# A change to a kernel

A Trainium2 kernel in raw Bass. Each change is traced through the code before it is run; then its result is given, and at the end why.

## The inputs

The reference program's inputs, by name, type and shape:

~~~text
x: float32 [16, 64, 512]
ctx_4096: float32 [16, 64, 512]
pos_BxS2: int32 [16, 64]
mask_BxSxS2_ik0: int32 [16, 64, 64]
L0_xattn_Wq: float32 [512, 4096]
L0_xattn_bq: float32 [4096]
L0_xattn_Wkv: float32 [512, 2048]
L0_xattn_bkv: float32 [2048]
L0_xattn_Wo: float32 [4096, 512]
L0_xattn_bo: float32 [512]
L0_ffn_W_base: float32 [512, 512]
L0_ffn_b_base: float32 [512]
L0_ffn_W_gate: float32 [8, 512]
L0_ffn_W_thr: float32 [1, 512]
L0_ffn_b_thr: float32 [1]
L0_ffn_A: float32 [8, 16, 512]
L0_ffn_B: float32 [8, 512, 16]
L1_xattn_Wq: float32 [512, 4096]
L1_xattn_Wk: float32 [512, 1024]
L1_xattn_Wv: float32 [512, 1024]
L1_xattn_Wo: float32 [4096, 512]
L1_ffn_W_res: float32 [16, 512]
L1_ffn_W_pre: float32 [4, 512]
L1_ffn_W_post: float32 [4, 512]
L1_ffn_H_res_base: float32 [4, 4]
L1_ffn_H_pre_base: float32 [4]
L1_ffn_H_post_base: float32 [4]
L1_ffn_gate: float32 [1]
L1_ffn_W_branch: float32 [128, 128]
~~~

## The kernel

This version passes the check below. Parts that the changes do not touch are left out, as marked.

~~~python
from contextlib import ExitStack
import numpy as np
import concourse.bass as bass
from concourse import mybir
ALU = mybir.AluOpType
ACT = mybir.ActivationFunctionType
AX = mybir.AxisListType
F32 = mybir.dt.float32
F32R = mybir.dt.float32r
I32 = mybir.dt.int32
U8 = mybir.dt.uint8
P = 128
B, S = 16, 64
D = 512
NT = B * S
TILES = NT // P
HALF = NT // 2
HT = TILES // 2
HB = B // 2
KC = D // P
GROUPS, GH, DH = 8, 4, 128
PAIRS = HB // 2
EXPERTS, RANK = 8, 16
STREAMS, CH = 4, 128
MAX_POS = 512
SCALE = 1.0 / float(np.sqrt(np.float32(DH)))
MASKED = float(np.float32(-1e9) * np.sqrt(np.float32(DH)))
LN_EPS = 1e-5
RMS_EPS = 1.1920929e-07
TAU = 0.1
DVE_TILES, ACT_TILES = 4, 3
SEGMENTS, ROUNDS, ROUND = 3, 4, 4
START_LEVELS, SEGMENT_LEVELS = 5, 3 + 6 * ROUNDS * ROUND
RING = 6
FFN0_SET = GROUPS
L1_SET = GROUPS + 1
def bass_two_layers(nc, x_in_ap, ctx_t, pos, mask, wq0, bqkv0, wkv0, wo0, bo0, wbase_t, bbase, gates_t,
                    b_thr, a_t, b_mat, wq1, wk1, wv1, wo1, mix_t, mix_base, gate, w_branch, tables, out):
    with ExitStack() as ctx:
        def sb(name, shape, dt=F32):
            return ctx.enter_context(nc.sbuf_tensor(name, shape, dt))
        def sem(name):
            return ctx.enter_context(nc.semaphore(name))
# ... lines 44 to 60 left out
        o_hi = sb("o_hi", [P, GH, HALF], F32R)
# ... lines 62 to 65 left out
        cos = sb("cos", [P, NT])
        sin = sb("sin", [P, NT])
# ... lines 68 to 84 left out
        ring = ctx.enter_context(nc.psum_tensor("ring", [P, RING, 512], F32))
        scores = ctx.enter_context(nc.psum_tensor("scores", [P, 2, 512], F32))
# ... lines 87 to 99 left out
        pos_order, onehot_ready, tables_ready = sem("pos_order"), sem("onehot_ready"), sem("tables_ready")
        tables_hi_done, tables_lo_done = sem("tables_hi_done"), sem("tables_lo_done")
        tables_out, mask_done = sem("tables_out"), sem("mask_done")
# ... lines 103 to 108 left out
        gate_exp_in, gate_exp_out, gate_wide, gate_wide_t, hw_ready, ffn_sum, ffn_added = [
            sem(n) for n in ("gate_exp_in", "gate_exp_out", "gate_wide", "gate_wide_t", "hw_ready", "ffn_sum", "ffn_added")]
# ... lines 111 to 120 left out
        att = [{n: sem(f"{n}{layer}") for n in (
            "scores_ready",
            "masked",
            "row_max",
            "shifted",
            "exp_done",
# ... lines 127 to 145 left out
        )} for layer in range(2)]
        def layer_of(a):
            return 1 if a is att[1] else 0
        def bank(s, j):
            return ring[:, (15 * (s % 2) + j) % RING, :]
        def tok(t):
            return slice(t * P, (t + 1) * P)
        def half(h):
            return slice(h * HALF, (h + 1) * HALF)
        def qk_done(a):
            return a["qk_out"] if layer_of(a) else a["qk_read"]
# ... lines 157 to 160 left out
        def by_seq(ap):
            return ap.rearrange("p (b s) -> p b s", s=S)
        def o_view(o, b):
            return o[:, :, tok(b)].rearrange("p h (b q) -> p b h q", b=2)
        tables_raw = probs[:].rearrange("p a b k -> p (a b k)")
        tables_hi, tables_lo = (w[:].rearrange("p h n -> p (h n)")[:, 0:KC * 2 * P] for w in (wo_hi, wo_lo))
        def one_hots(c):
            return (o_hi, o_lo)[c // 2][:, 2 * (c % 2):2 * (c % 2) + 2, :].rearrange("p a n -> p (a n)")
        table_bank = [ring[:, b, :] for b in (3, 4, 5, 1)]
        z_nat_of = [q, rot, q, rot, q, wo_raw, wq_raw, wo_raw]
        Z, T, K = (rot[:, 2, i * P:(i + 1) * P].rearrange("p (t i j) -> p t i j", i=STREAMS, j=STREAMS) for i in range(3))
        lse = rot[:, 3, 0:2 * TILES * STREAMS].rearrange("p (a t n) -> p a t n", a=2, n=STREAMS)
        fac = rot[:, 3, 64:64 + 2 * TILES * STREAMS].rearrange("p (a t n) -> p a t n", a=2, n=STREAMS)
        red = rot[:, 3, 128:128 + 2 * TILES * STREAMS].rearrange("p (a t n) -> p a t n", a=2, n=STREAMS)
        pool_terms = [rot[:, 0:2, :], probs[:].rearrange("p a b k -> p a (b k)")]
        def mix_term(i, j):
            return (cos, sin)[j // 2][:, half(j % 2)] if i % 2 else q[:, j, :]
        mix_bank = [ring[:, b, :] for b in (5, 0)]
        sum_bank = [ring[:, b, :] for b in (4, 5, 2)]
        def levels_done(c):
            return c * (2 * SEGMENT_LEVELS) + 2 * START_LEVELS
        def halves(ap, h):
            return ap[:, h * HT:(h + 1) * HT]
        def over_rows(ap):
            return ap.unsqueeze(2).broadcast_to([P, HT, STREAMS, STREAMS])
        def over_cols(ap):
            return ap.unsqueeze(3).broadcast_to([P, HT, STREAMS, STREAMS])
        def turned(ap):
            return ap.rearrange("p t i j -> p t j i")
# ... lines 190 to 199 left out
            def qkv_loads(layer):
                return ((wq_raw, wq_of[layer], D, wq_in, wq_lo_done),
                        (wk_raw, wk_of[layer], DH, wk_in, wk_lo_done),
                        (wv_raw, wv_of[layer], DH, wv_in, wv_lo_done))
            def load_w(raw, src, width, arrived, split, g, split_sets):
                if split_sets is not None:
                    sp.wait_ge(split, split_sets)
                sp.dma_start(raw[:], src[:, :, bass.ds(g * width, width)]).then_inc(arrived, 16)
            def load_qkv(layer, g, split_sets):
                for load in qkv_loads(layer):
                    load_w(*load, g, split_sets)
            def load_qk_bias(g):
                sp.dma_start(qk_bias[:], bqkv0[:, bass.ds(g * (GH + 2), GH + 1)]).then_inc(qk_bias_in, 16)
            def load_v_bias(g):
                sp.dma_start(v_bias[:], bqkv0[:, bass.ds(g * (GH + 2) + GH, 2)]).then_inc(v_bias_in, 16)
            def load_wo(layer, g):
                sp.dma_start(wo_raw[:], wo_of[layer][:, bass.ds(g, 1), :, :].rearrange("p a h n -> p (a h) n")).then_inc(wo_in, 16)
# ... lines 217 to 272 left out
        def _(pe):
            def split_product(dst, hi_a, lo_a, hi_b, lo_b, stop=True):
                n = len(hi_a)
                for c in range(n):
                    pe.matmul(dst, hi_a[c], hi_b[c], start=(c == 0), stop=False)
                    pe.matmul(dst, hi_a[c], lo_b[c], start=False, stop=False)
                    last = pe.matmul(dst, lo_a[c], hi_b[c], start=False, stop=stop and c == n - 1)
                return last
            def chunks(w, cols=slice(0, DH)):
                return [w[:, c, cols] for c in range(w.shape[1])]
            def norm_turn(m, tiles=range(HT)):
                for t in tiles:
                    pe.wait_ge(z_nat_ready, HT * m + t + 1)
                    if HT * m + t >= 2:
                        pe.wait_ge(z_split, HT * m + t - 1)
                    dst = scores[:, t % 2, :]
                    for c in range(KC):
                        last = pe.transpose(dst[:, tok(c)], z_nat_of[m][:, t, tok(c)], ident[:])
                    last.then_inc(zt_ready, 1)
            def project_qk(a, h, dst_of, new_set=None, previous=None, prologue=False):
                if new_set is not None and not prologue:
                    pe.wait_ge(wq_hi_done, new_set + 1)
                    pe.wait_ge(wq_lo_done, new_set + 1)
                for i in range(GH):
                    if prologue and i < GH - 1:
                        pe.wait_ge(wq_hi_part, (GH - 1) * layer_of(a) + i + 1)
                        pe.wait_ge(wq_lo_part, (GH - 1) * layer_of(a) + i + 1)
                    elif prologue:
                        pe.wait_ge(wq_hi_done, new_set + 1)
                        pe.wait_ge(wq_lo_done, new_set + 1)
                    if previous is not None and i >= 1:
                        pe.wait_ge(a["o_split"], previous + i)
                    split_product(dst_of(1 + i), chunks(wq_hi, tok(i)), chunks(wq_lo, tok(i)),
                                  chunks(z_hi, half(h)), chunks(z_lo, half(h))).then_inc(a["qk_ready"], 1)
                if prologue and layer_of(a):
                    norm_turn(5, (0, 1))
                if new_set is not None:
                    pe.wait_ge(wk_hi_done, new_set + 1)
                    pe.wait_ge(wk_lo_done, new_set + 1)
                    pe.wait_ge(ctx_lo_done, 1)
                if previous is not None:
                    pe.wait_ge(a["o_split"], previous + GH)
                split_product(dst_of(1 + GH), chunks(wk_hi), chunks(wk_lo),
                              chunks(ctx_hi, half(h)), chunks(ctx_lo, half(h))).then_inc(a["qk_ready"], 1)
            def project_out(a, dst_of, tiles=range(HT)):
                for i in tiles:
                    split_product(dst_of(7 + i), chunks(o_hi, tok(i)), chunks(o_lo, tok(i)),
                                  chunks(wo_hi, slice(0, D)), chunks(wo_lo, slice(0, D))).then_inc(a["op_ready"], 1)
            def step(a, g, h, first=False, last=False):
                s = g * 2 + h
                n = g + L1_SET * layer_of(a)
                def make_scores():
                    pe.wait_ge(qk_done(a), s * 5 + 5)
                    if first:
                        pe.wait_ge(z_split, HT * (4 * layer_of(a) + 2))
                    else:
                        pe.wait_ge(a["pt_split"], s * 4)
                    for hp in range(2):
                        for b in range(HB):
                            width = 2 * S if b < HB - 1 else S
                            mm = pe.matmul(scores[:, hp, b * S:b * S + width],
                                           q_by_seq[:, b, 2 * hp:2 * hp + 2, :].rearrange("p h s -> p (h s)"),
                                           k[:, b * S:b * S + width], start=True, stop=True)
                        mm.then_inc(a["scores_ready"], 1)
                if not first:
                    make_scores()
                if h == 0:
                    pe.wait_ge(wv_hi_done, n + 1)
                    pe.wait_ge(wv_lo_done, n + 1)
                if first:
                    pe.wait_ge(a["qk_read"], 3)
                elif not (isinstance(s, int) and s == 1):
                    pe.wait_ge(a["o_added"], s * 4 - 4)
                split_product(bank(h, 0), chunks(wv_hi), chunks(wv_lo),
                              chunks(ctx_hi, half(h)), chunks(ctx_lo, half(h))).then_inc(a["vt_ready"], 1)
                if first:
                    make_scores()
                    if not layer_of(a):
                        pe.wait_ge(tables_out, 4)
                        pe.wait_ge(ctx_lo_done, 2)
                if last:
                    pe.wait_ge(a["o_split"], s * 4)
                    pe.wait_ge(wo_hi_done, g + GROUPS * layer_of(a) + 1)
                    pe.wait_ge(wo_lo_done, g + GROUPS * layer_of(a) + 1)
                    project_out(a, lambda j: bank(h, j))
                else:
                    project_qk(a, 1 - h, lambda j: bank(h, j), new_set=(n + 1 if h else None),
                               previous=(None if first else s * 4 - 4))
                for hp in range(2):
                    pe.wait_ge(a["probs_ready"], s * 2 + hp + 1)
                    for b in range(PAIRS):
                        mm = pe.transpose(scores[:, hp, tok(b)],
                                          probs[:, hp, 2 * b:2 * b + 2, :].rearrange("p b k -> p (b k)"), ident[:])
                    mm.then_inc(a["pt_ready"], 1)
                pe.wait_ge(a["vt_out"], s + 1)
                for b in range(PAIRS):
                    mm = pe.transpose(bank(h, 6)[:, tok(b)], v_t[:, tok(b)], ident[:])
                mm.then_inc(a["vtr_ready"], 1)
                if not first and not last:
                    pe.wait_ge(a["o_split"], s * 4)
                    if h:
                        n_wo = g + GROUPS * layer_of(a)
                        pe.wait_ge(wo_hi_done, n_wo + 1)
                        pe.wait_ge(wo_lo_done, n_wo + 1)
                    pe.wait_ge(a["qk_read"], s * 5 + 5 + GH)
                    project_out(a, lambda j: bank(h, j), (0, 1))
                if not last:
                    pe.wait_ge(a["qk_read"], s * 5 + 10)
                pe.wait_ge(a["v_split"], s + 1)
                for b in range(PAIRS):
                    if b % 2 == 0:
                        pe.wait_ge(a["pt_split"], s * 4 + b + 2)
                    if b >= 2 and not first:
                        pe.wait_ge(a["o_added"], s * 4 - 4 + b - 1)
                    dst = bank(h, 11 + b)
                    pe.matmul(dst, v_hi[:, b, :], probs_t_hi[:, b, :, :], start=True, stop=False)
                    pe.matmul(dst, v_hi[:, b, :], probs_t_lo[:, b % 2, :, :], start=False, stop=False)
                    pe.matmul(dst, v_lo[:, b, :], probs_t_hi[:, b, :, :], start=False, stop=True).then_inc(a["pv_ready"], 1)
                    if b == 1 and not first and not last:
                        project_out(a, lambda j: bank(h, j), (2, 3))
            def look_up_tables():
                pe.wait_ge(att[0]["qk_read"], GH)
                pe.wait_ge(tables_lo_done, 1)
                for c in range(KC):
                    pe.wait_ge(onehot_ready, c + 1)
                    for i, dst in enumerate(table_bank):
                        cols = slice((2 * c + i // 2) * P, (2 * c + i // 2 + 1) * P)
                        pe.matmul(dst, tables_hi[:, cols], one_hots(c)[:, half(i % 2)], start=(c == 0), stop=False)
                        mm = pe.matmul(dst, tables_lo[:, cols], one_hots(c)[:, half(i % 2)], start=False, stop=(c == KC - 1))
                mm.then_inc(tables_ready, 1)
            def attention(layer):
                a = att[layer]
                if not layer:
                    norm_turn(0)
                pe.wait_ge(z_split, HT * (4 * layer + 1))
                project_qk(a, 0, lambda j: bank(1, j), new_set=L1_SET * layer, prologue=True)
                if layer:
                    norm_turn(5, (2, 3))
                else:
                    norm_turn(1)
                    look_up_tables()
                pe.wait_ge(zeros_made, 2)
                step(a, 0, 0, first=True)
                step(a, 0, 1)
                with pe.Fori(1, GROUPS - 1) as g:
                    step(a, g, 0)
                    step(a, g, 1)
                step(a, GROUPS - 1, 0)
                step(a, GROUPS - 1, 1, last=True)
                m = 4 * layer + 2
                norm_turn(m, (0, 1))
                pe.wait_ge(a["o_split"], 8 * GROUPS)
                pe.wait_ge(a["o_added"], 8 * GROUPS - 4)
                project_out(a, lambda j: bank(0, j), (0, 1))
                norm_turn(m, (2, 3))
                project_out(a, lambda j: bank(0, j), (2, 3))
            pe.wait_ge(ident_made, 2)
            attention(0)
            base_bank = [ring[:, b, :] for b in (4, 5, 0, 1)]
            for h in range(2):
                def base(tiles):
                    for t in tiles:
                        if h:
                            pe.wait_ge(ffn_added, t + 1)
                        mm = split_product(base_bank[t], chunks(z_hi, tok(HT * h + t)), chunks(z_lo, tok(HT * h + t)),
                                           chunks(wq_hi, slice(0, D)), chunks(wq_lo, slice(0, D)), stop=False)
                    return mm
                pe.wait_ge(z_split, HT * (3 + h))
                if h == 0:
                    pe.wait_ge(wk_lo_done, FFN0_SET + 1)
                    pe.wait_ge(wv_lo_done, FFN0_SET + 1)
                    pe.wait_ge(att[0]["o_added"], 8 * GROUPS - 1)
                else:
                    pe.wait_ge(hw_ready, 1)
# ... lines 447 to 452 left out
                if h == 0:
                    pe.wait_ge(att[0]["o_added"], 8 * GROUPS)
                base((0, 1))
                pe.wait_ge(ffn_hg_out, 2 * h + 2)
                for t in range(HT):
                    mm = pe.transpose(ring[:, 3, tok(t)], v_t[:, tok(t)], ident[:])
                mm.then_inc(gate_cols, 1)
                norm_turn(3 + h, (0, 1))
                base((2, 3)).then_inc(base_done, 1)
                pe.wait_ge(gate_wide, h + 1)
                for t in range(HT):
                    mm = pe.transpose(ring[:, 2, tok(t)], gate_wide_sb[:, t, :], ident[:])
                mm.then_inc(gate_wide_t, 1)
                norm_turn(3 + h, (2, 3))
                pe.wait_ge(hw_ready, h + 1)
                pe.wait_ge(wo_in, 16 * (FFN0_SET + 1))
                for t in range(HT):
                    pe.matmul(base_bank[t], rot[:, 0, tok(t)], wo_raw[:, 0, :], start=False, stop=True)\
                        .then_inc(ffn_sum, 1)
            pe.wait_ge(ffn_added, TILES)
            attention(1)
            for h in range(2):
                if h:
                    norm_turn(7)
                pe.wait_ge(z_split, HT * (7 + h))
                if h == 0:
# ... lines 479 to 481 left out
                pe.wait_ge(mix_out, h + 1)
                pe.wait_ge(att[1]["o_added"], 8 * GROUPS - 3 + h)
                for t in range(HT):
                    mm = pe.transpose(ring[:, 1 + h, tok(t)], (k, v_t)[h][:, tok(t)], ident[:])
                mm.then_inc(mix_cols, 1)
            for h in range(2):
                pe.wait_ge(pre_sum, 3 * h + 3)
                for t in range(HT):
                    mm = pe.transpose(ring[:, 2 + h, tok(t)], rot[:, h, tok(t)], ident[:])
                mm.then_inc(pre_t_ready, 1)
                pe.wait_ge(pre_t_out, h + 1)
                pe.wait_ge(wk_in, 16 * (L1_SET + GROUPS + 1))
                for t in range(HT):
                    mm = pe.matmul(ring[:, h, tok(t)], cos[:, tok(HT * h + t)], wk_raw[:, 0, :], start=True, stop=True)
                mm.then_inc(y_ready, 1)
            for i in range(ACT_TILES):
                for j in range(STREAMS):
# ... lines 499 to 502 left out
        def _(act):
            def norm_root(m):
                act.wait_ge(var_ready, m + 1)
                act.activation(rstd[:], rstd[:], ACT.Sqrt).then_inc(std_ready, 1)
            def norm_hi(m):
                for t in range(HT):
                    act.wait_ge(zt_ready, HT * m + t + 1)
                    act.activation(z_hi[:, :, tok(HT * (m % 2) + t)],
                                   scores[:, t % 2, :].rearrange("p (c n) -> p c n", c=KC), ACT.Copy)\
                        .then_inc(z_hi_ready, 1)
            def split_wq_hi_parts(loads):
                act.wait_ge(wq_in, loads * 16)
                for i in range(GH):
                    act.activation(wq_hi[:, :, tok(i)], wq_raw[:, :, tok(i)], ACT.Copy)\
                        .then_inc(wq_hi_done if i == GH - 1 else wq_hi_part, 1)
            def split_hi(raw, hi, arrived, loads, done):
                act.wait_ge(arrived, loads * 16)
                act.activation(hi[:], raw[:], ACT.Copy).then_inc(done, 1)
            def copy_qk(a, g, idx, parity):
                act.wait_ge(qk_bias_in, g * 16 + 16)
                for i in range(5):
                    act.wait_ge(a["qk_ready"], idx + i + 1)
                    src = bank(parity, 1 + i)
                    if i < GH:
                        act.activation(q_by_seq[:, :, i, :], by_seq(src), ACT.Identity, bias=qk_bias[:, i:i + 1])\
                            .then_inc(a["qk_read"], 1)
                    else:
                        act.activation(k[:], src, ACT.Identity, bias=qk_bias[:, GH:GH + 1]).then_inc(a["qk_read"], 1)
            def step(a, g, h, last=False):
                s = g * 2 + h
                n = g + L1_SET * layer_of(a)
                n_wo = g + GROUPS * layer_of(a)
                for hp in range(2):
                    act.wait_ge(a["shifted"], s * 2 + hp + 1)
                    act.activation(probs[:, hp], probs[:, hp], ACT.Exp, scale=SCALE).then_inc(a["exp_done"], 1)
                act.wait_ge(a["vt_ready"], s + 1)
                if layer_of(a):
                    act.activation(v_t[:], bank(h, 0), ACT.Copy).then_inc(a["vt_out"], 1)
                else:
                    act.wait_ge(v_bias_in, g * 16 + 16)
                    act.activation(v_t[:], bank(h, 0), ACT.Identity, bias=v_bias[:, 1:2]).then_inc(a["vt_out"], 1)
                if last and not layer_of(a):
                    split_hi(wq_raw, wq_hi, wq_in, FFN0_SET + 1, wq_hi_done)
                    split_hi(wk_raw, wk_hi, wk_in, FFN0_SET + 1, wk_hi_done)
                if last:
                    split_hi(wv_raw, wv_hi, wv_in, n + 2, wv_hi_done)
                if not layer_of(a) and not last:
                    copy_qk(a, g + h, s * 5 + 5, h)
                act.wait_ge(a["pt_ready"], s * 2 + 2)
                for second in range(2):
                    rows = slice(S * second, S * second + S)
                    act.activation(probs_t_hi[rows, :, second, :].rearrange("p b (a n) -> p b a n", a=2),
                                   scores[rows, :, :].rearrange("p a (b n) -> p b a n", b=PAIRS),
                                   ACT.Copy).then_inc(a["pt_hi_ready"], 1)
                act.wait_ge(a["vtr_ready"], s + 1)
                act.activation(v_hi[:], bank(h, 6).rearrange("p (b n) -> p b n", b=PAIRS), ACT.Copy).then_inc(a["v_hi_ready"], 1)
                if not last:
                    if h == 0:
                        if not (isinstance(g, int) and g == GROUPS - 1):
                            act.wait_ge(a["qk_ready"], s * 5 + 10)
                            split_hi(wq_raw, wq_hi, wq_in, n + 2, wq_hi_done)
                            split_hi(wk_raw, wk_hi, wk_in, n + 2, wk_hi_done)
                    else:
                        split_hi(wv_raw, wv_hi, wv_in, n + 2, wv_hi_done)
                for b in range(PAIRS):
                    if last and b == 2:
                        norm_root(4 * layer_of(a) + 2)
                    act.wait_ge(a["pv_ready"], s * 4 + b + 1)
                    act.activation(o_view(o_hi, b), bank(h, 11 + b).rearrange("p (b h q) -> p b h q", b=2, h=GH), ACT.Copy)\
                        .then_inc(a["o_hi_ready"], 1)
                if h == 0:
                    split_hi(wo_raw, wo_hi, wo_in, n_wo + 1 + layer_of(a), wo_hi_done)
            def attention(layer):
                a = att[layer]
                if layer:
                    act.wait_ge(base_done, 2)
                    split_wq_hi_parts(L1_SET + 1)
                    split_hi(wk_raw, wk_hi, wk_in, L1_SET + 1, wk_hi_done)
                    split_hi(wv_raw, wv_hi, wv_in, L1_SET + 1, wv_hi_done)
                    norm_root(5)
                else:
                    norm_root(0)
                    split_wq_hi_parts(1)
                    norm_hi(0)
                    split_hi(wk_raw, wk_hi, wk_in, 1, wk_hi_done)
                    act.wait_ge(ctx_in[0], 16)
                    act.activation(ctx_hi[:, :, half(0)], rot[:], ACT.Copy).then_inc(ctx_hi_done, 1)
                    act.wait_ge(tables_in, 16)
                    act.activation(tables_hi, tables_raw, ACT.Copy).then_inc(tables_hi_done, 1)
                    split_hi(wv_raw, wv_hi, wv_in, 1, wv_hi_done)
                    act.wait_ge(ctx_in[1], 16)
                    act.activation(ctx_hi[:, :, half(1)], wo_raw[:], ACT.Copy).then_inc(ctx_hi_done, 1)
                    norm_root(1)
                    copy_qk(a, 0, 0, 1)
                norm_hi(4 * layer + 1)
                if not layer:
                    act.wait_ge(tables_ready, 1)
                    for i in range(4):
                        act.activation((cos, sin)[i // 2][:, half(i % 2)], table_bank[i], ACT.Copy).then_inc(tables_out, 1)
                    act.wait_ge(bias_added, TILES)
                step(a, 0, 0)
                step(a, 0, 1)
                with act.Fori(1, GROUPS - 1) as g:
                    step(a, g, 0)
                    step(a, g, 1)
                step(a, GROUPS - 1, 0)
                step(a, GROUPS - 1, 1, last=True)
# ... lines 610 to 616 left out
            for h in range(2):
                for i, dst in enumerate((k, v_t)):
                    act.wait_ge(ffn_hg_ready, 2 * h + i + 1)
                    act.activation(dst[:], ring[:, 2 + i, :], ACT.Copy).then_inc(ffn_hg_out, 1)
                act.wait_ge(gate_exp_in, h + 1)
                act.activation(gate_w[:], gate_w[:], ACT.Exp).then_inc(gate_exp_out, 1)
# ... lines 623 to 626 left out
            def squares(h):
                for t in range(HT * h, HT * h + HT):
                    if t >= 1:
                        act.wait_ge(sq_done, t)
                    act.activation(probs[:].rearrange("p a b k -> p (a b k)")[:, (t % 2) * D:(t % 2 + 1) * D],
                                   (wq_raw, wo_raw)[h][:, t % HT, :], ACT.Square,
                                   accum_out=rms[:, t:t + 1]).then_inc(sq_done, 1)
            def mix_logits_out(h):
                act.wait_ge(mix_ready, h + 1)
                act.activation((k, v_t)[h][:], mix_bank[h], ACT.Copy).then_inc(mix_out, 1)
# ... lines 637 to 650 left out
            def mixed_out(i):
                act.wait_ge(act_sum, i + 1)
                act.activation(x[:, DVE_TILES + i, :], sum_bank[i], ACT.Copy).then_inc(act_mixed, 1)
            def exp_k(h):
                return act.activation(halves(K, h), halves(T, h), ACT.Exp)
# ... lines 656 to 663 left out
            def refresh(c):
                for h in range(2):
                    act.wait_ge(sink_order, levels_done(c) - 1 + h)
                    f = fac[:, :, h * HT:(h + 1) * HT]
                    act.activation(f, f, ACT.Ln).then_inc(sink_from_act, 1)
                for h in range(2):
                    act.wait_ge(sink_to_act, 8 + c * 2 + h + 1)
                    exp_k(h).then_inc(sink_from_act, 1)
# ... lines 672 to 694 left out
            def split_lo(raw, hi, lo, hi_done, sets, done):
                pool.wait_ge(hi_done, sets)
                pool.tensor_tensor(lo[:], raw[:], hi[:], ALU.subtract).then_inc(done, 1)
            def split_wq_lo_parts(sets):
                for i in range(GH):
                    if i < GH - 1:
                        pool.wait_ge(wq_hi_part, (GH - 1) * (sets > 1) + i + 1)
                    else:
                        pool.wait_ge(wq_hi_done, sets)
                    pool.tensor_tensor(wq_lo[:, :, tok(i)], wq_raw[:, :, tok(i)], wq_hi[:, :, tok(i)], ALU.subtract)\
                        .then_inc(wq_lo_done if i == GH - 1 else wq_lo_part, 1)
            def add_bias(m):
                for t in range(HT):
                    tile = HT * (m % 2) + t
                    pool.wait_ge(z_nat_ready, HT * m + t + 1)
                    pool.tensor_tensor(x[:, tile, :], x[:, tile, :], bias_rows[m // 2], ALU.add).then_inc(bias_added, 1)
            def turn_add(a, idx, parity):
                for i in range(5):
                    b = (parity + i) % 2
                    pool.wait_ge(a["qk_read"], idx + i + 1)
                    pool.tensor_tensor(q_by_seq[:, :, i, :] if i < GH else by_seq(k[:]),
                                       by_seq(rot[:, b, :]), by_seq(rot[:, 2 + b, :]), ALU.add)\
                        .then_inc(a["qk_out"], 1)
            def step(a, g, h, last=False):
                s = g * 2 + h
                n = g + L1_SET * layer_of(a)
                n_wo = g + GROUPS * layer_of(a)
                if last:
                    pool.wait_ge(wv_lo_done, n + 1)
                    pool.memset(wv_raw[:], 0.0).then_inc(pads_made, 1)
                for hp in range(2):
                    pool.wait_ge(a["row_inv"], s * 2 + hp + 1)
                    pool.tensor_tensor(probs[:, hp], probs[:, hp],
                                       row_inv_sb[:, hp, :].unsqueeze(2).broadcast_to([P, HB, S]), ALU.mult)\
                        .then_inc(a["probs_ready"], 1)
                if layer_of(a) and not last:
                    turn_add(a, s * 5 + 5, 1 - h)
                if not last:
                    if h == 0:
                        if not (isinstance(g, int) and g == GROUPS - 1):
                            split_lo(wq_raw, wq_hi, wq_lo, wq_hi_done, n + 2, wq_lo_done)
                            split_lo(wk_raw, wk_hi, wk_lo, wk_hi_done, n + 2, wk_lo_done)
                    else:
                        split_lo(wv_raw, wv_hi, wv_lo, wv_hi_done, n + 2, wv_lo_done)
                if last and not layer_of(a):
                    split_lo(wq_raw, wq_hi, wq_lo, wq_hi_done, FFN0_SET + 1, wq_lo_done)
                    split_lo(wk_raw, wk_hi, wk_lo, wk_hi_done, FFN0_SET + 1, wk_lo_done)
                if last:
                    split_lo(wv_raw, wv_hi, wv_lo, wv_hi_done, n + 2, wv_lo_done)
                if h == 0:
                    split_lo(wo_raw, wo_hi, wo_lo, wo_hi_done, n_wo + 1, wo_lo_done)
            def attention(layer):
                a = att[layer]
                if layer:
                    turn_add(a, 0, 0)
                step(a, 0, 0)
                step(a, 0, 1)
                with pool.Fori(1, GROUPS - 1) as g:
                    step(a, g, 0)
                    step(a, g, 1)
                step(a, GROUPS - 1, 0)
                step(a, GROUPS - 1, 1, last=True)
# ... lines 757 to 821 left out
        def _(dve):
            def norm_stats(m, t):
                tile = HT * (m % 2) + t
                if m and t == 0:
                    dve.wait_ge(norm_order, (2 * HT + 1) * m)
                    dve.wait_ge(z_nat_ready, HT * m)
                if m < 2:
                    dve.wait_ge(x_in[m % 2], 16)
                elif m in (4, 5):
                    dve.wait_ge(ffn_added, tile + 1)
                else:
                    dve.wait_ge(att[m // 4]["o_added"], 8 * GROUPS - 2 * HT + tile + 1)
                dve.bn_stats(stats[:, t, :], x[:, tile, :]).then_inc(norm_order, 1)
            def norm_finish(m):
                base = (2 * HT + 1) * m
                if m == 6:
                    dve.wait_ge(wq_lo_done, L1_SET + GROUPS)
                if m == 7:
                    dve.wait_ge(wo_lo_done, 2 * GROUPS)
                for t in range(HT):
                    dve.wait_ge(norm_order, base + t + 1)
                    dve.bn_aggr(mean_var[:, t, :], stats[:, t, :]).then_inc(norm_order, 1)
                dve.wait_ge(norm_order, base + 2 * HT)
                dve.tensor_scalar(rstd[:], mean_var[:, :, 1], LN_EPS, None, ALU.add).then_inc(var_ready, 1)
                dve.wait_ge(std_ready, m + 1)
                dve.reciprocal(rstd[:], rstd[:]).then_inc(norm_order, 1)
                dve.wait_ge(norm_order, base + 2 * HT + 1)
                for t in range(HT):
                    dve.tensor_scalar(z_nat_of[m][:, t, :], x[:, HT * (m % 2) + t, :], mean_var[:, t, 0:1], rstd[:, t:t + 1],
                                      ALU.subtract, ALU.mult).then_inc(z_nat_ready, 1)
            def norm_nat(m):
                for t in range(HT):
                    norm_stats(m, t)
                norm_finish(m)
            def norm_lo(m, tiles=range(HT)):
                for t in tiles:
                    dve.wait_ge(z_hi_ready, HT * m + t + 1)
                    cols = tok(HT * (m % 2) + t)
                    dve.tensor_tensor(z_lo[:, :, cols], scores[:, t % 2, :].rearrange("p (c n) -> p c n", c=KC),
                                      z_hi[:, :, cols], ALU.subtract).then_inc(z_split, 1)
            def turn_qk(a, idx, parity_bank, parity, h, products=range(5)):
                for i in products:
                    b = (parity + i) % 2
                    src = bank(parity_bank, 1 + i)
                    dve.wait_ge(a["qk_ready"], idx + i + 1)
                    if not (isinstance(idx, int) and idx + i < 2):
                        dve.wait_ge(a["qk_out"], idx + i - 1)
                    dve.tensor_tensor(rot[:, b, :], src, cos[:, half(h)], ALU.mult)
                    dve.tensor_tensor(rot[0:64, 2 + b, :], src[64:128, :], sin[64:128, half(h)], ALU.mult)
                    dve.tensor_tensor(rot[64:128, 2 + b, :], src[0:64, :], sin[0:64, half(h)], ALU.mult)\
                        .then_inc(a["qk_read"], 1)
            def add_out(a, s, h_prev, tiles=range(HT), norm=None):
                for i in tiles:
                    tile = HT * h_prev + i
                    dve.wait_ge(a["op_ready"], s * 4 - 4 + i + 1)
                    dve.tensor_tensor(x[:, tile, :], bank(1 - h_prev, 7 + i), x[:, tile, :], ALU.add).then_inc(a["o_added"], 1)
                    if norm is not None:
                        norm_stats(norm, i)
            def step(a, g, h, first=False, last=False):
                s = g * 2 + h
                for hp in range(2):
                    dve.wait_ge(a["scores_ready"], s * 2 + hp + 1)
                    if layer_of(a):
                        dve.memset(row_max_sb[:, hp, :], 0.0)
                        dve.copy_predicated(scores[:, hp, :], masked_out[:, h * HB:(h + 1) * HB, :].rearrange("p b k -> p (b k)"),
                                            masked_value[:].broadcast_to([P, HB * S])).then_inc(a["masked"], 1)
                        dve.wait_ge(a["masked"], s * 2 + hp + 1)
                    dve.tensor_reduce(row_max_sb[:, hp, :], scores[:, hp, :].rearrange("p (b k) -> p b k", k=S), AX.X, ALU.max)\
                        .then_inc(a["row_max"], 1)
                for hp in range(2):
                    dve.wait_ge(a["row_max"], s * 2 + hp + 1)
                    if not first:
                        dve.wait_ge(a["pt_ready"], s * 2)
                    dve.tensor_tensor(probs[:, hp], scores[:, hp, :].rearrange("p (b k) -> p b k", k=S),
                                      row_max_sb[:, hp, :].unsqueeze(2).broadcast_to([P, HB, S]), ALU.subtract)\
                        .then_inc(a["shifted"], 1)
                for hp in range(2):
                    dve.wait_ge(a["exp_done"], s * 2 + hp + 1)
                    dve.tensor_reduce(row_sum_sb[:, hp, :], probs[:, hp], AX.X, ALU.add).then_inc(a["row_sum"], 1)
                for hp in range(2):
                    dve.wait_ge(a["row_sum"], s * 2 + hp + 1)
                    if not first:
                        dve.wait_ge(a["probs_ready"], s * 2)
                    dve.reciprocal(row_inv_sb[:, hp, :], row_sum_sb[:, hp, :]).then_inc(a["row_inv"], 1)
                if layer_of(a) and not last:
                    turn_qk(a, s * 5 + 5, h, 1 - h, 1 - h)
                if last:
                    add_out(a, s, 0, norm=4 * layer_of(a) + 2)
                def probs_t_low(two):
                    for second in range(2):
                        rows = slice(S * second, S * second + S)
                        dve.wait_ge(a["pt_hi_ready"], s * 2 + second + 1)
                        dve.tensor_tensor(probs_t_lo[rows, :, second, :].rearrange("p b (a n) -> p b a n", a=2),
                                          scores[rows, :, two * 2 * P:(two + 1) * 2 * P].rearrange("p a (b n) -> p b a n", b=2),
                                          probs_t_hi[rows, 2 * two:2 * two + 2, second, :].rearrange("p b (a n) -> p b a n", a=2),
                                          ALU.subtract).then_inc(a["pt_split"], 1)
                def o_low(pairs):
                    for b in pairs:
                        dve.wait_ge(a["o_hi_ready"], s * 4 + b + 1)
                        dve.tensor_tensor(o_view(o_lo, b), bank(h, 11 + b).rearrange("p (b h q) -> p b h q", b=2, h=GH),
                                          o_view(o_hi, b), ALU.subtract).then_inc(a["o_split"], 1)
                probs_t_low(0)
                dve.wait_ge(a["v_hi_ready"], s + 1)
                dve.tensor_tensor(v_lo[:], bank(h, 6).rearrange("p (b n) -> p b n", b=PAIRS), v_hi[:], ALU.subtract)\
                    .then_inc(a["v_split"], 1)
                if not first and not last:
                    add_out(a, s, 1 - h, (0, 1))
                dve.wait_ge(a["pv_ready"], s * 4 + 2)
                probs_t_low(1)
                if last:
                    norm_finish(4 * layer_of(a) + 2)
                o_low((0, 1))
                if not first and not last:
                    add_out(a, s, 1 - h, (2, 3))
                o_low((2, 3))
            def attention(layer):
                a = att[layer]
                if layer:
                    turn_qk(a, 0, 1, 0, 0, (0, 1, 2, 3))
                    norm_lo(5, (0, 1))
                    turn_qk(a, 0, 1, 0, 0, (4,))
                    norm_lo(5, (2, 3))
                else:
                    norm_nat(0)
                    norm_lo(0)
                    clamp_positions()
                    split_ctx_lo(0)
                    make_one_hots()
                    norm_nat(1)
                    norm_lo(1)
                    split_ctx_lo(1)
                    dve.wait_ge(mask_in, 32)
                    dve.tensor_scalar(masked_out[:], probs[:].bitcast(I32).rearrange("p a b k -> p (a b) k"), 0, None,
                                      ALU.is_equal).then_inc(mask_done, 1)
                dve.wait_ge(mask_done, 2)
                step(a, 0, 0, first=True)
                if not layer:
                    dve.wait_ge(bias_added, TILES)
                step(a, 0, 1)
                with dve.Fori(1, GROUPS - 1) as g:
                    step(a, g, 0)
                    step(a, g, 1)
                step(a, GROUPS - 1, 0)
                step(a, GROUPS - 1, 1, last=True)
                for tiles in ((0, 1), (2, 3)):
                    norm_lo(4 * layer + 2, tiles)
                    add_out(a, 2 * GROUPS, 1, tiles, norm=4 * layer + 3)
                norm_finish(4 * layer + 3)
            def make_one_hots():
                dve.wait_ge(pos_order, 4)
                dve.wait_ge(ident_made, 1)
                for c in range(KC):
                    dve.tensor_scalar(one_hots(c), sin[:], pos_col[:, c:c + 1], None, ALU.is_equal).then_inc(onehot_ready, 1)
            def clamp_positions():
                dve.wait_ge(pos_in, 16)
                dve.tensor_copy(sin[:], cos[:].bitcast(I32)).then_inc(pos_order, 1)
                dve.wait_ge(pos_order, 1)
                dve.tensor_scalar(cos[:], sin[:], 0.0, float(MAX_POS), ALU.is_lt, ALU.mult).then_inc(pos_order, 1)
                dve.wait_ge(pos_order, 2)
                dve.tensor_tensor(sin[:], sin[:], cos[:], ALU.add).then_inc(pos_order, 1)
                dve.wait_ge(pos_order, 3)
                dve.tensor_scalar(sin[:], sin[:], 0.0, float(MAX_POS - 1), ALU.max, ALU.min).then_inc(pos_order, 1)
            def split_ctx_lo(h):
                raw = wo_raw[:] if h else rot[:]
                dve.wait_ge(ctx_hi_done, h + 1)
                dve.tensor_tensor(ctx_lo[:, :, half(h)], raw, ctx_hi[:, :, half(h)], ALU.subtract).then_inc(ctx_lo_done, 1)
            dve.memset(masked_value[:], MASKED).then_inc(mask_done, 1)
            attention(0)
# ... lines 990 to 993 left out
                def over_experts(ap):
                    return ap.broadcast_to([P, HT, EXPERTS])
# ... lines 996 to 1079 left out
            def level(after, levels, done, build):
                for h in range(2):
                    dve.wait_ge(after, levels * 2 - 1 + h)
                    build(h).then_inc(done, 1)
# ... lines 1084 to 1146 left out
def rotary_tables():
    inv = (np.float32(1.0) / np.float32(10000.0) ** (np.arange(0, DH, 2, dtype=np.float32) / np.float32(DH))).astype(np.float32)
    angle = np.arange(MAX_POS, dtype=np.float32)[:, None] * inv[None, :]
    c, s = np.cos(angle).astype(np.float32), np.sin(angle).astype(np.float32)
    return np.ascontiguousarray(np.concatenate([c, c, s, -s], axis=1))
def kernel(**inputs):
# ... lines 1153 to 1178 left out
    args = [nc.dram_tensor(name, v.shape, mybir.dt.from_np(v.dtype), kind="ExternalInput").ap() for name, v in arrays.items()]
    out = nc.dram_tensor("out_x", (NT, D), F32, kind="ExternalOutput").ap()
# ... lines 1181 to 1184 left out
~~~

## The check

Each version is built for the chip and then run in the instruction-level simulator with its race detector on. The run must end, and the outputs must be finite and agree with the reference within bounds. A version can fail by a data race, a semaphore race, a deadlock, NaN or inf, wrong values, a read of memory that it has not written, or a refusal by the build. The simulator fills memory that was never written with NaN and refuses most reads of bytes that still belong to an earlier tile.

## Change 1, to the kernel above

~~~diff
--- before.py
+++ after.py
@@ -166,7 +166,7 @@
         tables_hi, tables_lo = (w[:].rearrange("p h n -> p (h n)")[:, 0:KC * 2 * P] for w in (wo_hi, wo_lo))
         def one_hots(c):
             return (o_hi, o_lo)[c // 2][:, 2 * (c % 2):2 * (c % 2) + 2, :].rearrange("p a n -> p (a n)")
-        table_bank = [ring[:, b, :] for b in (3, 4, 5, 1)]
+        table_bank = [ring[:, b, :] for b in (1, 2, 3, 4)]
         z_nat_of = [q, rot, q, rot, q, wo_raw, wq_raw, wo_raw]
         Z, T, K = (rot[:, 2, i * P:(i + 1) * P].rearrange("p (t i j) -> p t i j", i=STREAMS, j=STREAMS) for i in range(3))
         lse = rot[:, 3, 0:2 * TILES * STREAMS].rearrange("p (a t n) -> p a t n", a=2, n=STREAMS)
@@ -294,6 +294,8 @@
                     pe.wait_ge(wq_hi_done, new_set + 1)
                     pe.wait_ge(wq_lo_done, new_set + 1)
                 for i in range(GH):
+                    if prologue and layer_of(a):
+                        pe.wait_ge(ffn_added, HT + i + 1)
                     if prologue and i < GH - 1:
                         pe.wait_ge(wq_hi_part, (GH - 1) * layer_of(a) + i + 1)
                         pe.wait_ge(wq_lo_part, (GH - 1) * layer_of(a) + i + 1)
@@ -318,9 +320,20 @@
                 for i in tiles:
                     split_product(dst_of(7 + i), chunks(o_hi, tok(i)), chunks(o_lo, tok(i)),
                                   chunks(wo_hi, slice(0, D)), chunks(wo_lo, slice(0, D))).then_inc(a["op_ready"], 1)
+            def look_up_tables(part):
+                pe.wait_ge(tables_lo_done, 1)
+                for c in range(KC):
+                    pe.wait_ge(onehot_ready, c + 1)
+                    for i in range(2):
+                        dst = table_bank[2 * part + i]
+                        cols = slice((2 * c + part) * P, (2 * c + part + 1) * P)
+                        pe.matmul(dst, tables_hi[:, cols], one_hots(c)[:, half(i)], start=(c == 0), stop=False)
+                        mm = pe.matmul(dst, tables_lo[:, cols], one_hots(c)[:, half(i)], start=False, stop=(c == KC - 1))
+                mm.then_inc(tables_ready, 1)
             def step(a, g, h, first=False, last=False):
                 s = g * 2 + h
                 n = g + L1_SET * layer_of(a)
+                tables_too = first and not layer_of(a)
                 def make_scores():
                     pe.wait_ge(qk_done(a), s * 5 + 5)
                     if first:
@@ -343,18 +356,19 @@
                     pe.wait_ge(a["qk_read"], 3)
                 elif not (isinstance(s, int) and s == 1):
                     pe.wait_ge(a["o_added"], s * 4 - 4)
+                elif not layer_of(a):
+                    pe.wait_ge(tables_out, 4)
                 split_product(bank(h, 0), chunks(wv_hi), chunks(wv_lo),
                               chunks(ctx_hi, half(h)), chunks(ctx_lo, half(h))).then_inc(a["vt_ready"], 1)
                 if first:
                     make_scores()
                     if not layer_of(a):
-                        pe.wait_ge(tables_out, 4)
                         pe.wait_ge(ctx_lo_done, 2)
                 if last:
                     pe.wait_ge(a["o_split"], s * 4)
                     pe.wait_ge(wo_hi_done, g + GROUPS * layer_of(a) + 1)
                     pe.wait_ge(wo_lo_done, g + GROUPS * layer_of(a) + 1)
-                    project_out(a, lambda j: bank(h, j))
+                    project_out(a, lambda j: bank(h, j), (0, 1))
                 else:
                     project_qk(a, 1 - h, lambda j: bank(h, j), new_set=(n + 1 if h else None),
                                previous=(None if first else s * 4 - 4))
@@ -376,8 +390,12 @@
                         pe.wait_ge(wo_lo_done, n_wo + 1)
                     pe.wait_ge(a["qk_read"], s * 5 + 5 + GH)
                     project_out(a, lambda j: bank(h, j), (0, 1))
+                if last:
+                    project_out(a, lambda j: bank(h, j), (2,))
                 if not last:
                     pe.wait_ge(a["qk_read"], s * 5 + 10)
+                if tables_too:
+                    look_up_tables(0)
                 pe.wait_ge(a["v_split"], s + 1)
                 for b in range(PAIRS):
                     if b % 2 == 0:
@@ -388,18 +406,11 @@
                     pe.matmul(dst, v_hi[:, b, :], probs_t_hi[:, b, :, :], start=True, stop=False)
                     pe.matmul(dst, v_hi[:, b, :], probs_t_lo[:, b % 2, :, :], start=False, stop=False)
                     pe.matmul(dst, v_lo[:, b, :], probs_t_hi[:, b, :, :], start=False, stop=True).then_inc(a["pv_ready"], 1)
-                    if b == 1 and not first and not last:
-                        project_out(a, lambda j: bank(h, j), (2, 3))
-            def look_up_tables():
-                pe.wait_ge(att[0]["qk_read"], GH)
-                pe.wait_ge(tables_lo_done, 1)
-                for c in range(KC):
-                    pe.wait_ge(onehot_ready, c + 1)
-                    for i, dst in enumerate(table_bank):
-                        cols = slice((2 * c + i // 2) * P, (2 * c + i // 2 + 1) * P)
-                        pe.matmul(dst, tables_hi[:, cols], one_hots(c)[:, half(i % 2)], start=(c == 0), stop=False)
-                        mm = pe.matmul(dst, tables_lo[:, cols], one_hots(c)[:, half(i % 2)], start=False, stop=(c == KC - 1))
-                mm.then_inc(tables_ready, 1)
+                    if b == 1 and not first:
+                        project_out(a, lambda j: bank(h, j), (3,) if last else (2, 3))
+                    if b == 1 and tables_too:
+                        look_up_tables(1)
+                        pe.wait_ge(tables_out, 2)
             def attention(layer):
                 a = att[layer]
                 if not layer:
@@ -410,7 +421,6 @@
                     norm_turn(5, (2, 3))
                 else:
                     norm_turn(1)
-                    look_up_tables()
                 pe.wait_ge(zeros_made, 2)
                 step(a, 0, 0, first=True)
                 step(a, 0, 1)
@@ -420,12 +430,14 @@
                 step(a, GROUPS - 1, 0)
                 step(a, GROUPS - 1, 1, last=True)
                 m = 4 * layer + 2
+                pe.wait_ge(a["o_split"], 8 * GROUPS - 2)
+                pe.wait_ge(a["o_added"], 8 * GROUPS - 4)
+                project_out(a, lambda j: bank(0, j), (0, 1))
                 norm_turn(m, (0, 1))
                 pe.wait_ge(a["o_split"], 8 * GROUPS)
-                pe.wait_ge(a["o_added"], 8 * GROUPS - 4)
-                project_out(a, lambda j: bank(0, j), (0, 1))
+                project_out(a, lambda j: bank(0, j), (2,))
                 norm_turn(m, (2, 3))
-                project_out(a, lambda j: bank(0, j), (2, 3))
+                project_out(a, lambda j: bank(0, j), (3,))
             pe.wait_ge(ident_made, 2)
             attention(0)
             base_bank = [ring[:, b, :] for b in (4, 5, 0, 1)]
@@ -469,7 +481,6 @@
                 for t in range(HT):
                     pe.matmul(base_bank[t], rot[:, 0, tok(t)], wo_raw[:, 0, :], start=False, stop=True)\
                         .then_inc(ffn_sum, 1)
-            pe.wait_ge(ffn_added, TILES)
             attention(1)
             for h in range(2):
                 if h:
@@ -528,7 +539,11 @@
                             .then_inc(a["qk_read"], 1)
                     else:
                         act.activation(k[:], src, ACT.Identity, bias=qk_bias[:, GH:GH + 1]).then_inc(a["qk_read"], 1)
-            def step(a, g, h, last=False):
+            def tables_result(part):
+                act.wait_ge(tables_ready, part + 1)
+                for i in range(2):
+                    act.activation((cos, sin)[part][:, half(i)], table_bank[2 * part + i], ACT.Copy).then_inc(tables_out, 1)
+            def step(a, g, h, first=False, last=False):
                 s = g * 2 + h
                 n = g + L1_SET * layer_of(a)
                 n_wo = g + GROUPS * layer_of(a)
@@ -556,6 +571,9 @@
                                    ACT.Copy).then_inc(a["pt_hi_ready"], 1)
                 act.wait_ge(a["vtr_ready"], s + 1)
                 act.activation(v_hi[:], bank(h, 6).rearrange("p (b n) -> p b n", b=PAIRS), ACT.Copy).then_inc(a["v_hi_ready"], 1)
+                tables_too = first and not layer_of(a)
+                if tables_too:
+                    tables_result(0)
                 if not last:
                     if h == 0:
                         if not (isinstance(g, int) and g == GROUPS - 1):
@@ -564,6 +582,8 @@
                             split_hi(wk_raw, wk_hi, wk_in, n + 2, wk_hi_done)
                     else:
                         split_hi(wv_raw, wv_hi, wv_in, n + 2, wv_hi_done)
+                if tables_too:
+                    tables_result(1)
                 for b in range(PAIRS):
                     if last and b == 2:
                         norm_root(4 * layer_of(a) + 2)
@@ -596,11 +616,8 @@
                     copy_qk(a, 0, 0, 1)
                 norm_hi(4 * layer + 1)
                 if not layer:
-                    act.wait_ge(tables_ready, 1)
-                    for i in range(4):
-                        act.activation((cos, sin)[i // 2][:, half(i % 2)], table_bank[i], ACT.Copy).then_inc(tables_out, 1)
                     act.wait_ge(bias_added, TILES)
-                step(a, 0, 0)
+                step(a, 0, 0, first=True)
                 step(a, 0, 1)
                 with act.Fori(1, GROUPS - 1) as g:
                     step(a, g, 0)
@@ -906,7 +923,7 @@
                 if layer_of(a) and not last:
                     turn_qk(a, s * 5 + 5, h, 1 - h, 1 - h)
                 if last:
-                    add_out(a, s, 0, norm=4 * layer_of(a) + 2)
+                    add_out(a, s, 0, (0, 1), norm=4 * layer_of(a) + 2)
                 def probs_t_low(two):
                     for second in range(2):
                         rows = slice(S * second, S * second + S)
@@ -924,13 +941,16 @@
                 dve.wait_ge(a["v_hi_ready"], s + 1)
                 dve.tensor_tensor(v_lo[:], bank(h, 6).rearrange("p (b n) -> p b n", b=PAIRS), v_hi[:], ALU.subtract)\
                     .then_inc(a["v_split"], 1)
-                if not first and not last:
+                if last:
+                    add_out(a, s, 0, (2,), norm=4 * layer_of(a) + 2)
+                elif not first:
                     add_out(a, s, 1 - h, (0, 1))
                 dve.wait_ge(a["pv_ready"], s * 4 + 2)
                 probs_t_low(1)
+                o_low((0, 1))
                 if last:
+                    add_out(a, s, 0, (3,), norm=4 * layer_of(a) + 2)
                     norm_finish(4 * layer_of(a) + 2)
-                o_low((0, 1))
                 if not first and not last:
                     add_out(a, s, 1 - h, (2, 3))
                 o_low((2, 3))
@@ -963,9 +983,9 @@
                     step(a, g, 1)
                 step(a, GROUPS - 1, 0)
                 step(a, GROUPS - 1, 1, last=True)
-                for tiles in ((0, 1), (2, 3)):
-                    norm_lo(4 * layer + 2, tiles)
-                    add_out(a, 2 * GROUPS, 1, tiles, norm=4 * layer + 3)
+                for projected, turned_tiles in (((0, 1), (0, 1)), ((2,), (2, 3)), ((3,), ())):
+                    add_out(a, 2 * GROUPS, 1, projected, norm=4 * layer + 3)
+                    norm_lo(4 * layer + 2, turned_tiles)
                 norm_finish(4 * layer + 3)
             def make_one_hots():
                 dve.wait_ge(pos_order, 4)
~~~

### Trace

1. The hunks, in diff order.
 - `table_bank` moves from ring banks 3, 4, 5, 1 to 1, 2, 3, 4.
 - PE `project_qk` gains, in the layer 1 prologue, `ffn_added` waits of `HT + i + 1`.
 - `look_up_tables(part)` is split in two; `tables_ready` now reaches 2.
 - PE `step`: the `tables_out` 4 wait moves from step 0 to the V product of step 1 in layer 0. The last step's `project_out` is cut into (0, 1), (2,), (3,). The lookups go before and inside the PV loop, with a `tables_out` 2 wait.
 - PE `attention`: the closing projections are reordered, with an `o_split` 62 wait.
 - PE drops `wait_ge(ffn_added, TILES)`.
 - ACT: `tables_result(part)` and a `first` flag.
 - DVE `step`: `add_out` is cut up for the last step and `o_low((0, 1))` goes before `norm_finish`.
 - DVE `attention`: `add_out` now precedes `norm_lo` at the end.

2. Bank map. `bank(s, j)` is `(15 * (s % 2) + j) % RING`, so h=0 gives j%6 and h=1 gives (3+j)%6. The prologue writes Q products to 4, 5, 0, 1 and K to 2. Step 0 puts V in 0, Q and K in 1..5, V^T in 0, PV in 5, 0, 1, 2. Step 1 puts V in 3, Q and K in 4, 5, 0, 1, 2.

3. Does step 0's `project_qk` overwrite unread banks now that its `tables_out` wait has gone? Banks 1, 2, 4, 5 hold prologue products. `make_scores` comes first and waits `qk_done(a)` for 0*5+5 = 5, which in layer 0 is `qk_read`; all five are read. Bank 3 has no printed earlier user in the prologue. The V product in bank 0 waits `qk_read` 3, the product that sat there. Closed.

4. Lookup part 0 writes banks 1 and 2 after `pe.wait_ge(a["qk_read"], s * 5 + 10)`, that is 10, so ACT has read step 0's products in 1..5. PV b=0 goes to bank 5 (K product, read). PV b=1 goes to bank 0, whose V^T is read by ACT and then DVE; `v_split` 1 covers both. Part 1 writes 3 and 4, also free. PV b=2 and b=3 go to banks 1 and 2, still holding cosine results: `pe.wait_ge(tables_out, 2)` precedes them. Part 0 gives exactly two increments, for banks 1 and 2. Closed.

5. Step 1 writes V into bank 3 (sine half 0) and Q into bank 4. For s = 1 the `o_added` branch is false, so `elif not layer_of(a)` waits `tables_out` 4. The next products land in 5, 0, 1, 2 behind `o_split` 1..4, PV pairs 0..3 in the same order. Inside the loop s is not an int and takes the `o_added` branch. Closed.

6. Operands of the late lookup: the one-hots lie in `o_hi` and `o_lo`, the tables in `wo_hi` and `wo_lo`. Are they overwritten early? ACT writes `o_hi` only after `tables_result(1)`, which waits `tables_ready` 2, raised on the last lookup matmul. DVE writes `o_lo` after `o_hi_ready`. ACT's `split_hi(wo_raw, wo_hi, ...)` ends step 0, and Pool's `wo_lo` waits `wo_hi_done`. `tables_raw` is `probs`, but the matmuls read only the split copies. `cos` and `sin` are written after all four one-hots have been made, since PE waits `onehot_ready` 4. The column index `2*c + part` equals the old `2*c + i//2`. Each bank's accumulation group opens with start at c=0 and closes at c=3; the Trainium skill's PSUM page makes the clear per bank, and the two interleaved groups are in separate banks. Closed.

7. Can step 0 cycle? ACT runs `v_hi`, `tables_result(0)`, the wq/wk splits, `tables_result(1)`, then `o_hi`. PE runs part 0 before waiting `v_split`, then PV 0 and 1, part 1, then `tables_out` 2, which ACT gives before any split. PV 0 and 1 need `pt_split` 2 and `v_split` 1, which DVE issues before its `pv_ready` 2 wait. DVE's `o_low` waits for `o_hi`, later on ACT, and PE's part 1 needs nothing from it. The splits wait for loads on SP, whose lines 217 to 272 are partly left out; no printed line makes those loads depend on the tables. No printed cycle.

8. Last step, s=15. `project_out` tiles go to `bank(1, 7+i)` = 4, 5, 0, 1; V^T in 3; PV in 2, 3, 4, 5. Tiles 0 and 1 wait `o_split` 60 and, earlier, `o_added` 56. Tile 2 into bank 0 and tile 3 into bank 1 fall under the same waits. PV b=2 into bank 4 needs tile 0 added: `o_added` 60-4+1 = 57; b=3 needs 58. DVE adds those two before `probs_t_low(0)`. PV b=1 overwrites V^T in bank 3 after `v_split` 16.

9. Can the last step deadlock? DVE adds tile 2 on `op_ready` 59, which PE issues before its `v_split` wait. It then waits `pv_ready` 62, does `o_low((0, 1))` on `o_hi` 61 and 62, which ACT makes before `norm_root` at b=2, then adds tile 3 on `op_ready` 60, issued by PE right after PV b=1. `norm_finish` gives `var_ready`, ACT answers, then pairs 2 and 3 follow. Norm stats wait `o_added` 57+t, matching the add just made. No cycle.

10. Closing projections. Tiles 0 and 1 use `tok(i)` of `o_hi`/`o_lo`, the columns `o_view(o, b)` writes for pair i, so `o_split` 62 is enough. Targets are banks 1 and 2: bank 1 held step 15's tile 3, covered by `o_added` 60; bank 2 held PV b=0, covered by `o_split` 61. Tile 2 goes to bank 3 (PV b=1) and tile 3 to bank 4 (PV b=2), both after `o_split` 64. The weights were waited for in the last step.

11. Order there: DVE adds tiles 0 and 1 on `op_ready` 61 and 62, then `norm_lo` (0, 1), add 63, `norm_lo` (2, 3), add 64. PE does project (0, 1), turn (0, 1), project 2, turn (2, 3), project 3. Turn tile 2 needs `z_split` 9, given by the first `norm_lo`. The turns overwrite `scores` only after `z_nat_ready` 9, which DVE raises after its `probs_t_low(1)`. `norm_stats(3, 0)` waits `norm_order` 27 and `z_nat_ready` 12, both met by `norm_finish(2)`. In layer 1, m=6 and 7, the shifts are the same.

12. The dropped `ffn_added` 8 wait: `base_bank` is 4, 5, 0, 1 and the layer 1 prologue writes 4, 5, 0, 1. Waits of 5, 6, 7, 8 match tile HT+t bank by bank, and K in bank 2 comes after 8. `rot[:, 0]`, read by the FFN matmuls, is rewritten by `turn_qk` only after `qk_ready`, which follows them on PE; the TensorE page states matmuls complete in program order. New weights wait `wq_hi_part` 4..6, behind `base_done` 2. The adding lines are partly left out, but `norm_stats` and the h=1 `base` rely on the same tile count. Closed.

13. No fault is found. The riskiest new access is PV b=2 into bank 1 while cosine results are being evacuated; `pe.wait_ge(tables_out, 2)` closes it. Residual doubt is an unseen waiter on `tables_ready` or `tables_out`. The forecast is a pass.

Verdict before the run: it passes the check (chance of passing: 87 in 100).

### Result

The version passed the check.

## Why change 1 passed

A near version failed with a data race:

~~~text
RaceCondition: Single-core race (core 0)
WRITE(o_hi) without proper synchronization with prior op READ(o_hi) which is PE instruction #216, but this WRITE is only synchronized with PE instructions through #211.
Prior Instruction I-449 :  PE Matmult out=[dt.float32@ring_set+1536:[[3072, 128], [1, 512]]] in=[dt.float32r@o_hi_set:[[2048, 128], [1, 512]], dt.float32r@wo_lo_set+128:[[2048, 128], [1, 128]]] start_tensor_calc=False stop_tensor_calc=False tile_size=(128, 128) tile_position=(0, 0) 
[cut]
~~~

From that version to this one:

~~~diff
--- before.py
+++ after.py
@@ -583,9 +583,9 @@
                     else:
                         split_hi(wv_raw, wv_hi, wv_in, n + 2, wv_hi_done)
+                if tables_too:
+                    tables_result(1)
                 for b in range(PAIRS):
                     if last and b == 2:
                         norm_root(4 * layer_of(a) + 2)
-                    if tables_too and b == 2:
-                        tables_result(1)
                     act.wait_ge(a["pv_ready"], s * 4 + b + 1)
                     act.activation(o_view(o_hi, b), bank(h, 11 + b).rearrange("p (b h q) -> p b h q", b=2, h=GH), ACT.Copy)\
~~~

The delicate place is the one-hot matrix in `o_hi`. `one_hots(0)` and `one_hots(1)` live there, and the change delays `look_up_tables(1)` until after the second PV product of step 0. ACT then rewrites the same bytes with `o_view(o_hi, b)`.

For b = 0 and 1, `act.wait_ge(a["pv_ready"], s * 4 + b + 1)` shows only that the PV products issued before the second lookup are finished. What covers the lookup is `tables_result(1)`, placed before the loop: its `act.wait_ge(tables_ready, part + 1)` waits for 2, raised on the last lookup matmul.

The near version called it inside the loop under `b == 2`, so pairs 0 and 1 were written first. Its message names a write of `o_hi` that is not synchronized with a prior PE read of `o_hi`. The read matmul writes ring offset 1536, which is bank 3, with `wo_lo` from column 128: this is c = 0, part 1. The write is likely the copy of pair 0 or 1, since the text is cut. PE was ordered only through #211, while the read is #216.

The deciding rule comes from the code and the message: the overwrite must be ordered after the reading matmul, for example by a wait on a semaphore raised by that matmul or by a later one on PE. Before the change `tables_ready` was awaited ahead of step 0.

The trace in hindsight. The forecast was right. Step 6 decided it: "ACT writes `o_hi` only after `tables_result(1)`, which waits `tables_ready` 2" is the ordering whose absence the near run reports. Step 13 ranked PV b=2 into bank 1 as riskiest; that access is guarded by `tables_out` 2, but the near run failed on `o_hi`.

Step 7 left the SP loads open, and step 12 closed on FFN adding lines that it could only infer, because neither is fully printed. The pass settles both in the simulator, and with them the doubt in step 13 about unseen waiters on `tables_ready` or `tables_out`. A run on a chip is not run.

To carry over. When a matmul that reads borrowed scratch is moved later on PE, check that every writer reclaiming that scratch is ordered after it before its first write, for example by a wait, its own or that of an engine it waits for, on a semaphore raised by that matmul, or by a later one on PE, since a wait on products issued earlier on PE does not cover it.
